# Transformer block: feed-forward, causal self-attention and cross-attention with split float products

A Trainium2 kernel in raw Bass, and a series of changes to it. Each change is traced through the code, then its result is given.

The kernel runs a feed-forward stage, then causal self-attention, then cross-attention, with every engine walking one fixed plan of attention items in program order. Each float operand of a split product is stored as a rounded high part and a low remainder, and `PASSES` multiplies high by high, high by low and low by high. Projections of both attention stages and the `R` and `T` transposes share two PSUM banks through `Banks`: a product waits until its bank has been read, raises `psum`, and its reader raises `read`. Self-attention runs in 16 slots per batch whose fills come from `FIRST_FILLS`, `FILLS`, `LAST_BATCH_FILLS` and `LAST_FILLS`, while `EARLY` inserts cross-attention items before or behind the last slots. Buffers placed with `at` reuse bytes of earlier stages, and semaphores listed in `done` hand those bytes over.

## The inputs

The reference program's inputs, by name, type and shape:

~~~text
x: float32 [8, 224, 512]
ctx_1024: float32 [8, 750, 512]
mask_BxS_bf0: bool [8, 224]
L0_xattn_sa_wqkv: float32 [512, 1536]
L0_xattn_sa_wproj: float32 [512, 512]
L0_xattn_sa_bproj: float32 [512]
L0_xattn_ed_wkv: float32 [512, 1024]
L0_xattn_ed_wq: float32 [512, 512]
L0_xattn_ed_wproj: float32 [512, 512]
L0_xattn_ed_bproj: float32 [512]
L0_xattn_ff_w1: float32 [512, 2048]
L0_xattn_ff_b1: float32 [2048]
L0_xattn_ff_w2: float32 [2048, 512]
L0_xattn_ff_b2: float32 [512]
L0_xattn_ln1_g: float32 [512]
L0_xattn_ln1_b: float32 [512]
L0_xattn_ln2_g: float32 [512]
L0_xattn_ln2_b: float32 [512]
L0_xattn_ln3_g: float32 [512]
L0_xattn_ln3_b: float32 [512]
~~~

## The kernel

This version passes the check below. Parts that the changes do not touch are left out, as marked.

~~~python
from contextlib import ExitStack
import concourse.bass as bass
from concourse import mybir
ALU = mybir.AluOpType
ACT = mybir.ActivationFunctionType
AX_X = mybir.AxisListType.X
F32 = mybir.dt.float32
F32R = mybir.dt.float32r
U8 = mybir.dt.uint8
P = 128
LN_EPS = 1e-5
CTX_TILES = 6
MASKED = -1e30
HI, LO = 0, 1
PASSES = ((HI, HI), (HI, LO), (LO, HI))
class WeightSplitter:
    def __init__(self, units, stage, landed, hi_done, lo_done):
        self.units, self.stage, self.landed = units, stage, landed
        self.hi_done, self.lo_done = hi_done, lo_done
    def load(self, sp, first=0, last=None):
        depth = len(self.stage)
        for n, (src, _, _) in list(enumerate(self.units))[first:last]:
            if n >= depth:
                sp.wait_ge(self.lo_done, n - depth + 1)
            sp.dma_start(self.stage[n % depth], src).then_inc(self.landed[n % depth], 16)
    def round_hi(self, act, n):
        depth = len(self.stage)
        _, dst, view = self.units[n]
        act.wait_ge(self.landed[n % depth], 16 * (n // depth + 1))
        act.copy(dst[:, HI], view(self.stage[n % depth])).then_inc(self.hi_done, 1)
    def keep_lo(self, eng, n):
        _, dst, view = self.units[n]
        eng.wait_ge(self.hi_done, n + 1)
        eng.tensor_tensor(dst[:, LO], view(self.stage[n % len(self.stage)]), dst[:, HI].bitcast(F32),
                          ALU.subtract).then_inc(self.lo_done, 1)
def stored(tile):
    return tile
def by_heads(tile):
    return tile.rearrange("p k (g j d) -> p (k g) j d", j=4, d=32)
# ... lines 40 to 46 left out
class LayerNorm:
# ... lines 48 to 58 left out
    def statistics(self, dve, t, src):
        dve.bn_stats(self.stats[:, t, :], src).then_inc(self.stats_done, 1)
# ... lines 61 to 68 left out
    def inverse_root(self, pool, r):
        pool.wait_ge(self.eps_done, r + 1)
        pool.tensor_tensor(self.rstd[:], self.var_eps[:], self.neg_half[0:self.part, 0:self.tiles],
                           ALU.pow).then_inc(self.rstd_done, 1)
    def normalise(self, eng, r, t, src, dst):
        if t == 0:
            eng.wait_ge(self.rstd_done, r + 1)
        eng.tensor_scalar(dst, src, self.mean_var[:, t, 0:1], self.rstd[:, t:t + 1],
                          ALU.subtract, ALU.mult).then_inc(self.xhat_done, 1)
class Banks:
    def __init__(self, plan, psum, read):
# ... lines 80 to 97 left out
    def bank(self, key):
        return self.place[key][0]
# ... lines 100 to 103 left out
    def wait_psum(self, eng, key):
        bank, n = self.place[key]
        eng.wait_ge(self.psum[bank], n + 1)
    def wait_read(self, eng, key):
        bank, n = self.place[key]
        eng.wait_ge(self.read[bank], n + 1)
# ... lines 110 to 118 left out
FIRST_ROUNDED = {0: (3,), 2: (4,), 3: (5,), 5: (6,), 7: (7, 8, 9), 9: (10,), 11: (11, 12, 13), 13: (14,), 15: (15,)}
NEXT_ROUNDED = {5: (0,), 7: (1,), 8: (2,), 9: (3,), 11: (4,), 13: (5,), 15: (6, 7)}
def feed_forward(nc, top, cn, at, ps, weights, ctx_tokens, x, ff_w1, ff_b1, ff_w2, ff_b2, ed_bproj, ln_params, next_weights,
                 x_cols, cols, ffn_out):
    B, T, C = x.shape
    FF = ff_w1.shape[1]
    KT, HT, CH = C // P, FF // P, FF // C
    TOK = 2 * P
    HALVES = B * T // TOK
    RING = HT // 2
    groups = [(0,)] + [(h, h + 1) for h in range(1, HALVES, 2)]
    LAST = len(groups) - 1
    tiles = [[2 * h + t for h in halves for t in range(2)] for halves in groups]
    TILES = 2 * HALVES
# ... lines 133 to 135 left out
    def sem(name):
        return top.enter_context(nc.semaphore("ff_" + name))
    def sb(name, shape, dt, offset):
        return at("ff_" + name, shape, dt, offset)
# ... lines 140 to 169 left out
    FFN = len(units)
# ... lines 171 to 174 left out
    def place(h):
        return slice(TOK * ((h + 1) % 2), TOK * ((h + 1) % 2) + TOK)
    def tokens(g):
        return place(0) if g == 0 else slice(0, 2 * TOK)
    def width(g):
        return TOK * len(groups[g])
# ... lines 181 to 188 left out
    def store_columns(sp, h):
        sp.wait_ge(cols_written, h + 1)
        sp.dma_start(col_halves[h], xcol).then_inc(cols_stored, 16)
    def store_result(sp, n):
        sp.wait_ge(y_done, n + 1)
        sp.dma_start(ffn_rows[n], y[:, n % 2]).then_inc(y_stored[n % 2], 16)
    def sync(sp):
        load_x(sp, 0)
# ... lines 197 to 218 left out
        sp.wait_ge(cols_stored, 16 * HALVES)
        sp.wait_ge(ws.lo_done, len(units) - 2)
        sp.dma_start(cols["tile"], x_cols[0]).then_inc(cols["landed"], 16)
    def last_store(sp):
        for n in tiles[LAST]:
            store_result(sp, n)
    def gpsimd(pool):
        ident, ready = cn["ident"], cn["ident_ready"]
        pool.memset(ident[:], 0.0).then_inc(ready, 1)
        pool.wait_ge(ready, 1)
        pool.affine_select(out=ident[:], in_=ident[:], compare_op=ALU.not_equal, fill=1.0, base=0,
                           pattern=[[-1, P]], channel_multiplier=1).then_inc(ready, 1)
        pool.memset(cn["neg_half"][:], -0.5).then_inc(ready, 1)
        pool.memset(cn["one"][:], 1.0).then_inc(ready, 1)
        pool.wait_ge(ready, 4)
        ln.inverse_root(pool, 0)
        pool.wait_ge(ws.lo_done, 1)
        ws.keep_lo(pool, 1)
        for g in range(len(groups)):
            following = groups[g + 1] if g < LAST else ()
            for m in range(HT):
                i = HT * g + m
                pool.wait_ge(hhi_done, i + 1)
                pool.tensor_tensor(hT[:, LO, m % RING, 0:width(g)], hrelu[i % 2][:, 0:width(g)],
                                   hT[:, HI, m % RING, 0:width(g)].bitcast(F32), ALU.subtract).then_inc(hlo_done, 1)
                if following and m == 7:
                    ln.inverse_root(pool, following[0])
                if following and m == (15 if g == 0 else 11):
                    ln.inverse_root(pool, following[1])
    def scalar(act):
        def prepare(h):
            for k in range(KT):
                act.wait_ge(xT_psum, KT * h + (k | 1) + 1)
                if k == 0 and h > 0:
                    act.wait_ge(cols_written, h + 1)
                act.activation(xT_f32[:, k, place(h)], ps_x[:, k], ACT.Identity, bias=cn["columns"][:, 5 * KT + k:5 * KT + k + 1],
                               scale=cn["columns"][:, 4 * KT + k:4 * KT + k + 1]).then_inc(xf_ready, 1)
        for u in range(2):
            ws.round_hi(act, u)
        act.wait_ge(vec_psum, 1)
        act.copy(cn["columns"][:], ps_h[0][:, 0:6 * KT + HT]).then_inc(columns_ready, 1)
        act.wait_ge(columns_ready, 1)
        prepare(0)
        ws.round_hi(act, 2)
        for g in range(len(groups)):
            for m in range(HT):
                i = HT * g + m
                act.wait_ge(h_psum, i + 1)
                if i >= 2:
                    act.wait_ge(hlo_done, i - 1)
                act.activation(hrelu[i % 2][:, 0:width(g)], ps_h[i % 2][:, 0:width(g)], ACT.Relu,
                               bias=b1[:, m:m + 1]).then_inc(relu_done, 1)
                for u in rounded_behind(g, m):
                    ws.round_hi(act, u)
            if g < LAST:
                for h in groups[g + 1]:
                    prepare(h)
    def add_bias(dve, n, t):
        dve.wait_ge(y_psum, n + 1)
        if n >= 2:
            dve.wait_ge(y_stored[n % 2], 16 * (n // 2))
        dve.tensor_tensor(y[:, n % 2], ps_y[t], bias[:], ALU.add).then_inc(y_done, 1)
    def vector(dve):
# ... lines 282 to 295 left out
        def split(h, tiles_of):
            for k in tiles_of:
                dve.wait_ge(xf_ready, KT * h + k + 1)
                dve.tensor_copy(xT[:, HI, k, place(h)], xT_f32[:, k, place(h)]).then_inc(xhi_done, 1)
                dve.wait_ge(xhi_done, KT * h + k + 1)
                dve.tensor_tensor(xT[:, LO, k, place(h)], xT_f32[:, k, place(h)], xT[:, HI, k, place(h)].bitcast(F32),
                                  ALU.subtract).then_inc(xlo_done, 1)
        normalise(0)
        ws.keep_lo(dve, 0)
        split(0, range(KT))
        dve.wait_ge(ws.lo_done, 2)
        ws.keep_lo(dve, 2)
        copy_columns(0)
# ... lines 309 to 311 left out
        for g in range(len(groups)):
            following = groups[g + 1] if g < LAST else ()
            for m in range(HT):
                i = HT * g + m
                dve.wait_ge(relu_done, i + 1)
                dve.tensor_copy(hT[:, HI, m % RING, 0:width(g)], hrelu[i % 2][:, 0:width(g)]).then_inc(hhi_done, 1)
                for u in rounded_behind(g, m):
                    ws.keep_lo(dve, u)
# ... lines 320 to 331 left out
    def last_add(dve):
        for t, n in enumerate(tiles[LAST]):
            add_bias(dve, n, t)
    def result(pe, g, c, of):
        pe.wait_ge(hlo_done, HT * g + KT * c + KT)
        if g == 0:
            pe.wait_ge(ws.lo_done, split_units[2, c])
        if c == 0:
            pe.wait_ge(y_done, tiles[g][0])
# ... lines 341 to 347 left out
    def tensor(pe):
# ... lines 349 to 358 left out
        def hidden(g, c):
            if c == 0 and g > 0:
                pe.wait_ge(xlo_done, KT * (groups[g][-1] + 1))
            if g == 0:
                pe.wait_ge(ws.lo_done, split_units[1, c])
            for m in range(KT * c, KT * c + KT):
                i = HT * g + m
                if i >= 2:
                    pe.wait_ge(relu_done, i - 1)
                for k in range(KT):
                    if i == 0:
                        pe.wait_ge(xlo_done, k + 1)
                    for n, (a, b) in enumerate(PASSES):
                        mm = pe.matmul(ps_h[i % 2][:, 0:width(g)], w1[c][:, a, k, P * (m % KT):P * (m % KT + 1)],
# ... lines 373 to 397 left out
    def last_result(pe):
        result(pe, LAST, CH - 1, range(len(tiles[LAST])))
        pe.wait_ge(y_done, TILES - 2)
# ... lines 401 to 403 left out
def xattn_kernel(nc, x, ctx_in, mask, wqkv, wproj, bproj, ed_wkv, ed_wq, ed_wproj, ed_bproj,
                 ff_w1, ff_b1, ff_w2, ff_b2, ln1_g, ln1_b, ln2_g, ln2_b, ln3_g, ln3_b, out):
    B, T, C = x.shape
    FF = ff_w1.shape[1]
    KT = C // P
    ffn_out = nc.dram_tensor("ffn_out", (B * T, C), F32, kind="Internal").ap()
    res_out = nc.dram_tensor("res_out", (B, T, C), F32, kind="Internal").ap()
    q2_out = nc.dram_tensor("q2_out", (B, 2, KT, P, T), F32, kind="Internal").ap()
    col_rows = nc.dram_tensor("x_cols", (KT, P, B * T), F32, kind="Internal").ap()
    x_cols = col_rows.rearrange("k p (b t) -> b p k t", t=T)
    with ExitStack() as top:
        cn = {
            "ident": top.enter_context(nc.sbuf_tensor("ident", [P, P], F32)),
            "columns": top.enter_context(nc.sbuf_tensor("columns", [P, 6 * KT + FF // P], F32)),
            "one": top.enter_context(nc.sbuf_tensor("one", [P, 1], F32)),
            "neg_half": top.enter_context(nc.sbuf_tensor("neg_half", [P, 8], F32)),
            "ident_ready": top.enter_context(nc.semaphore("ident_ready")),
        }
        w_a = top.enter_context(nc.sbuf_tensor("w_a", [P, 2, KT, C], F32R))
        w_b_place = nc.sbuf_base
        w_b = top.enter_context(nc.sbuf_tensor("w_b", [P, 2, KT, C], F32R))
        w_staged = nc.alloc_sbuf_tensor_at("w_staged", [P, 2, KT, C], F32, offset=w_b_place)
        ctx_tokens = top.enter_context(nc.sbuf_tensor("ctx_tokens", [P, CTX_TILES, C], F32))
        ctx_landed = top.enter_context(nc.semaphore("ctx_landed"))
        cols = {"tile": ctx_tokens[:, 0:2].rearrange("p a c -> p (a c)")[:, 0:KT * T].rearrange("p (k t) -> p k t", k=KT),
                "dram": col_rows, "landed": top.enter_context(nc.semaphore("cols_landed"))}
        base = nc.sbuf_base
        def at(name, shape, dt, offset):
            return nc.alloc_sbuf_tensor_at(name, shape, dt, offset=base + offset)
        w_c = at("w_c", [P, 2, KT, C], F32R, 22528)
        w_d = at("w_d", [P, 2, KT, C], F32R, 88064)
        ctx_ln = LayerNorm("ctx_ln", lambda n: top.enter_context(nc.semaphore(n)), at,
# ... lines 436 to 439 left out
        pair = top.enter_context(nc.psum_tensor("ps_pair", [P, 2, 512], F32))
        ps = [pair[:, 0], pair[:, 1], *(top.enter_context(nc.psum_tensor(f"ps_{i}", [P, 512], F32))[:] for i in range(2, 8))]
# ... lines 442 to 444 left out
        banks = Banks(plan, *([top.enter_context(nc.semaphore(f"acc_{n}{i}")) for i in range(2)] for n in ("psum", "read")))
# ... lines 446 to 486 left out
                        ff.last["tensor"](pe)
NEXT_CONTEXT = [-26, -31, -29]
NEXT_MEASURED = {-26: (2,), -25: (3,), -24: (4,), -23: (5,), -21: (0,), -20: (1,)}
LAST_MEASURED = 1
NEXT_NORMALISED = {-18: (0,), -17: (1,), -16: (2,), -15: (3,), -14: (4,), -13: (5,)}
STAGED_NEXT = -17
NEXT_ROUNDED_AT = [-4, -3, -2, -1]
BEFORE, BEHIND = 0, 1
def turned(m, a):
    return ("T", 0, m, a)
def turned_rest(m, a):
    return ("T_rest", 0, m, a)
def keys_of(G, a):
    return [("K", G, a, part) for part in range(2)]
def values_of(t):
    return [("V", 0, t, part) for part in range(2)]
def scores_of(first, last):
    return [("score", 0, u) for u in range(first, last)]
FIRST_IN_TURN = ("score", 0, 0)
EARLY = {
    (-14, BEHIND): [("pad",)],
    (-12, BEHIND): [turned(0, 0)],
    (-11, BEFORE): [turned_rest(0, 0)],
    (-11, BEHIND): [turned(1, 0)],
    (-10, BEFORE): [turned_rest(1, 0)],
    (-10, BEHIND): [turned(2, 0)],
    (-9, BEFORE): [turned_rest(2, 0)],
    (-9, BEHIND): [turned(3, 0)],
    (-8, BEFORE): [turned_rest(3, 0), ("context", 1, 0)],
    (-8, BEHIND): [turned(0, 1)],
    (-7, BEFORE): [turned_rest(0, 1)],
    (-7, BEHIND): [turned(1, 1)],
    (-6, BEFORE): [turned_rest(1, 1)],
    (-6, BEHIND): [turned(2, 1)],
    (-5, BEFORE): [turned_rest(2, 1)],
    (-5, BEHIND): [turned(3, 1)],
    (-4, BEFORE): [turned_rest(3, 1), ("context", 1, 1)],
    (1, BEHIND): keys_of(0, 0),
    (2, BEHIND): [("K_rest", 0, 0)],
    (3, BEHIND): keys_of(0, 1),
    (4, BEHIND): [("K_rest", 0, 1)],
    (6, BEFORE): [("queries", 0), *values_of(0)],
    (7, BEFORE): values_of(1),
    (11, BEHIND): keys_of(1, 0),
    (12, BEHIND): [("K_rest", 1, 0), ("statistics", 1, 0), ("statistics", 1, 1)],
    (13, BEHIND): [*keys_of(1, 1), ("statistics", 1, 2), ("statistics", 1, 3)],
    (15, BEHIND): [("K_rest", 1, 1), ("statistics", 1, 4), ("statistics", 1, 5), ("queries", 1), ("ones",), ("weights",)],
}
def plan_attention(B):
    other = plan_cross_attention(B)
    start = other.index(FIRST_IN_TURN)
    early = [item for slot in EARLY.values() for item in slot]
    assert set(early) >= set(other[:start])
    items = []
    for item in plan_self_attention(B):
        if item[0] == "other_stage":
            items += [("ca",) + o for o in EARLY.get(item[1:], ())]
        else:
            items.append(("sa",) + item)
# ... lines 546 to 548 left out
class Stage:
    def __init__(self, sync, gpsimd, scalar, vector, tensor, last=None, done=None):
        self.sync, self.gpsimd, self.scalar, self.vector, self.tensor = sync, gpsimd, scalar, vector, tensor
        self.last = last
        self.done = done
    def wait(self, eng, *names):
        for name in names:
            what, n = self.done[name]
            if name in ("outputs", "queries", "values"):
                what.wait_psum(eng, n)
            else:
                eng.wait_ge(what, n)
LAG = 2
ROUNDED = "TRQKY"
FILLS = {0: [("Y", -2, 1)], 1: [("Y", -2, 2)], 2: [("V", 0, 0)], 3: [("V", 0, 1)], 4: [("Y", -2, 3)], 5: [("P", -1, 0)],
         6: [("Q", 1, 0)], 7: [("P", -1, 1)], 8: [("K", 1, 0)], 9: [("Q", 1, 1)], 10: [("K", 1, 1)], 11: [("Q", 1, 2)],
         12: [("K", 1, 2), ("R", -1, 0)], 13: [("Q", 1, 3), ("R", -1, 1)], 14: [("K", 1, 3)], 15: [("Y", -1, 0)]}
LAST_FILLS = {0: [("Y", -2, 3)], 4: [("P", -1, 0)], 5: [("P", -1, 1)],
              10: [("R", -1, 0), ("R", -1, 1)], 12: [("Y", -1, 0)], 13: [("Y", -1, 1)], 14: [("Y", -1, 2), ("Y", -1, 3)]}
LAST_BATCH_FILLS = {0: [("Y", -2, 1)], 1: [("Y", -2, 2)], 2: [("V", 0, 0)], 3: [("V", 0, 1)], 4: [("Y", -2, 3)], 5: [("P", -1, 0)],
                    6: [("P", -1, 1)], 11: [("R", -1, 0)], 12: [("R", -1, 1)], 13: [("Y", -1, 0)], 14: [("Y", -1, 1)], 15: [("Y", -1, 2)]}
Y_WEIGHTS = [3, 5]
FIRST_FILLS = {0: [("Q", 0, 2)], 1: [("K", 0, 2)], 2: [("Q", 0, 3)], 3: [("K", 0, 3)]}
def plan_self_attention(B):
    def after(name, b, m):
        read = [] if name == "P" else [(name + "_read", b, m)]
        rest = {"P": [("P_add", b, m)], "V": [], "R": [("R_split", b, m)]}.get(name, [("split", name, b, m)])
        if (name, m) == ("P", 1):
            rest += [("variance", b), ("finish", b)]
        if (name, m) == ("Y", 3):
            rest.append(("store_queries", b))
        return read, rest
    slots = 16 * B + 16
    reads, rests = ({n: [] for n in range(slots + 4)} for _ in range(2))
    items = [("start",)]
    for m in range(2):
        items += [("T", 0, m), ("T_split", 0, m)]
    items.append(("load_columns", 1))
    for name, m in (("Q", 0), ("K", 0), ("Q", 1), ("K", 1), ("V", 0), ("V", 1)):
        read, rest = after(name, 0, m)
# ... lines 589 to 591 left out
    for n in range(slots):
# ... lines 593 to 603 left out
        G = (n - LAG - 4) // 4
# ... lines 605 to 609 left out
            rests[n + 2].append(("scale_lo", G))
        if b >= B - 1:
            items.append(("other_stage", n - 16 * B, BEFORE))
        if n < 4:
            fill = FIRST_FILLS[n]
        else:
            fill = [(name, b + d, m) for name, d, m in (FILLS[i] if b < B - 1 else (LAST_BATCH_FILLS if b < B else LAST_FILLS).get(i, []))
                    if 0 <= b + d < B and not (name == "V" and b == 0)]
        for name, c, m in fill:
            items.append((name, c, m))
            read, rest = after(name, c, m)
            reads[n + 1] += read
            rests[n + 1] += rest
        if b + 1 < B:
            if i in (3, 4):
                items.append(("T", b + 1, i - 3))
                rests[n + 1].append(("T_split", b + 1, i - 3))
            if i == 6 and b + 2 < B:
                items.append(("load_columns", b + 2))
            if i == 14:
                items.append(("masks", b + 1))
        normalised = (10, 11) if b < B - 1 else (9, 10) if b < B else (9, 9)
        items += [("normalise", b - 1, t) for t in range(2) if i == normalised[t] and 0 <= b - 1 < B]
        if i == 11 and 0 <= b - 1 < B:
            items.append(("store", b - 1))
        if n in Y_WEIGHTS:
            u = Y_WEIGHTS.index(n)
            items.append(("round_y", u))
# ... lines 638 to 644 left out
        left = n - 16 * B
        if left in NEXT_ROUNDED_AT:
            u = NEXT_ROUNDED_AT.index(left)
            items.append(("round_next", u))
# ... lines 649 to 656 left out
def self_attention(nc, top, cn, at, ps, banks, plan, w, w_staged, ctx_tokens, ctx_landed, ctx_ln, ctx_in, x, x_cols, cols, mask, bproj,
                   ed_wq, ed_wkv, ff, ffn_out, res_out, q2_out):
    B, T, C = x.shape
    KT = C // P
    H, HD, GH = 16, 32, 4
    TQ = T // 2
    SCALE = float(C) ** -0.5
    STACK = {"Q": (HI, LO, HI), "K": (HI, HI, LO)}
    KS = 3 * HD
    STACKED = 16 * 3
    TILES = 3
    def sem(name):
        return top.enter_context(nc.semaphore("sa_" + name))
    def sb(name, shape, dt, offset):
        return at("sa_" + name, shape, dt, offset)
# ... lines 672 to 726 left out
    def bank(item):
        return banks.bank(("sa",) + item)
    def wait_psum(eng, item):
        banks.wait_psum(eng, ("sa",) + item)
    def wait_read(eng, item):
        banks.wait_read(eng, ("sa",) + item)
    def wait_tile_read(eng, item):
        i, n = tile[item]
        eng.wait_ge(tile_read[i], n + 1)
# ... lines 736 to 739 left out
    def f_tile(item):
        t = f32[:, tile[item][0]]
        return t[:, 0:2 * T].rearrange("p (k t) -> p k t", k=2) if item[0] in "TR" else t[:, 0:T]
# ... lines 743 to 748 left out
    def tokens(a, b):
        return a[b].rearrange("(t p) c -> p t c", p=TQ)
    def load_mask(sp, b):
        sp.dma_start(mask_u8[:], mask[b].partition_broadcast(TQ)).then_inc(mask_landed, 16)
    def load_residual(sp, b):
        sp.dma_start(res[:], tokens(x, b)).then_inc(res_landed, 16)
    def load_ffn(sp, b):
        sp.dma_start(fin[:], tokens(ffn_tokens, b)).then_inc(fin_landed, 16)
    def sync(sp, item):
        name = item[0]
        if name == "start":
            ff.wait(sp, "hidden")
            load_mask(sp, 0)
            ff.wait(sp, "weights")
            ws.load(sp)
        if name == "stage_next":
            wait_psum(sp, ("K", B - 1, KT - 1))
            ws_next.load(sp)
        if name == "load_columns":
            b = item[1]
            sp.wait_ge(t_read, 2 * b)
            sp.dma_start(tin, x_cols[b]).then_inc(cols["landed"], 16)
        if name == "split" and item[1] in "QK":
            _, n, b, m = item
# ... lines 773 to 781 left out
        if name == "load_residual":
            if item[1] == 0:
                ff.wait(sp, "stored_0", "stored_1")
                sp.dma_start(bias[:], bproj.partition_broadcast(TQ)).then_inc(bias_landed, 16)
            else:
# ... lines 787 to 789 left out
        if name == "store":
            b = item[1]
            sp.wait_ge(fin_done, b + 1)
            sp.dma_start(tokens(res_out, b), fin[:]).then_inc(res_stored, 16)
        if name == "load_ffn":
            if item[1] > 0:
                sp.wait_ge(res_stored, 16 * item[1])
            load_ffn(sp, item[1])
        if name == "store_queries":
            b = item[1]
            wait_tile_read(sp, ("Y", b, KT - 1))
            for half in (HI, LO):
                sp.dma_start(q2_out[b, half].rearrange("k p t -> p k t"), yT[:, half].bitcast(F32))\
                    .then_inc(y_stored, 16)
        if name == "next_context":
            part = item[1]
            if part == 0:
                sp.wait_ge(t_read, 2 * B)
            else:
                sp.wait_ge(ws.lo_done, 2)
            sp.dma_start(ctx[:, 2 * part:2 * part + 2],
                         ctx_in[0].rearrange("(p t) c -> p t c", t=CTX_TILES)[:, 2 * part:2 * part + 2])\
                .then_inc(first_landed[part], 16)
    def gpsimd(pool, item):
        name = item[0]
        if name == "start":
            ff.wait(pool, "hidden")
            pool.memset(causal[:], 0.0).then_inc(causal_ready, 1)
            pool.wait_ge(causal_ready, 1)
            pool.affine_select(out=causal[:], in_=causal[:], compare_op=ALU.is_ge, fill=MASKED, base=0,
                               pattern=[[TQ, 2], [-1, T]], channel_multiplier=1).then_inc(causal_ready, 1)
            pool.wait_ge(causal_ready, 2)
        if name == "split":
            _, n, b, m = item
            wait_read(pool, item[1:])
            G = KT * b + m
            if n in "QK" and G >= 2:
                pool.wait_ge(stacked[n][(G - 2) % KT], STACKED * ((G - 2) // KT + 1))
            if n == "Y" and m == 0 and b > 0:
                pool.wait_ge(y_stored, 32 * b)
            split_exactly(pool, cn["one"], rounded(item[1:], HI), rounded(item[1:], LO), f_tile(item[1:]),
                          hi_done, hi_count[item[1:]]).then_inc(tile_read[tile[item[1:]][0]], 1)
        if name == "masks":
            b = item[1]
            pool.wait_ge(mask_ready, b + 1)
            row = masks[:, b % 2, 0]
            pool.tensor_tensor(masks[:, b % 2, 1], causal[:, 1], row, ALU.add).then_inc(mask_half, 1)
            pool.wait_ge(mask_half, b + 1)
            pool.tensor_tensor(row, causal[:, 0], row, ALU.add).then_inc(masks_ready, 1)
        if name == "add_bias":
            b = item[1]
            if b == 0:
                pool.wait_ge(bias_landed, 16)
            pool.wait_ge(res_landed, 16 * (b + 1))
            for t in range(2):
                pool.tensor_tensor(res[:, t], res[:, t], bias[:], ALU.add).then_inc(bias_added, 1)
        if name == "variance":
            ln2.inverse_root(pool, item[1])
        if name == "keep_next":
            ws_next.keep_lo(pool, item[1])
        if name == "next_statistics" and item[1] == LAST_MEASURED:
            ctx_ln.inverse_root(pool, 0)
        if name == "next_normalise":
            ctx_ln.normalise(pool, 0, item[1], ctx[:, item[1]], ctx[:, item[1]])
        if name == "finish":
            b = item[1]
            pool.wait_ge(fin_landed, 16 * (b + 1))
            for t in range(2):
                wait_read(pool, ("P", b, t))
            pool.tensor_tensor(fin[:], res[:], fin[:], ALU.add).then_inc(fin_done, 1)
    def scalar(act, item):
# ... lines 861 to 870 left out
        if name == "sums_read":
            G = item[1]
            act.wait_ge(o_psum, G + 1)
            act.copy(rinv_T[:, G % 2], ps_o[G % 2][:, T:2 * T]).then_inc(rinvT_done, 1)
        if name == "scale_hi":
            G = item[1]
            act.wait_ge(of_done, G + 1)
            if G % KT == 0 and G > 0:
                wait_psum(act, ("P", G // KT - 1, 1))
            act.copy(oT[:, HI, G % KT], of[:, G % 2]).then_inc(ohi_done, 1)
        if name == "round_y":
            ws.round_hi(act, item[1])
        if name == "round_next":
            if item[1] == 0:
                wait_psum(act, ("Q", B - 1, KT - 1))
            if item[1] >= 2:
                act.wait_ge(ws_next.lo_done, item[1] - 1)
            ws_next.round_hi(act, item[1])
        if name == "T":
# ... lines 890 to 921 left out
    def vector(dve, item):
# ... lines 923 to 944 left out
        if name == "recip":
            G = item[1]
# ... lines 947 to 951 left out
        if name == "scale":
            G = item[1]
# ... lines 954 to 958 left out
        if name == "scale_lo":
            G = item[1]
            dve.wait_ge(ohi_done, G + 1)
            dve.tensor_tensor(oT[:, LO, G % KT], of[:, G % 2], oT[:, HI, G % KT].bitcast(F32),
                              ALU.subtract).then_inc(olo_done, 1)
        if name in ("T_split", "R_split"):
            what = (name[0],) + item[1:]
# ... lines 966 to 969 left out
            else:
                wait_read(dve, what)
                if what[1] > 0 and what[2] == 0:
                    wait_psum(dve, ("Y", what[1] - 1, KT - 1))
            dve.tensor_copy(rounded(what, HI), f_tile(what)).then_inc(thi_done, 1)
            dve.wait_ge(thi_done, thi_count[what])
            dve.tensor_tensor(rounded(what, LO), f_tile(what), rounded(what, HI).bitcast(F32),
                              ALU.subtract).then_inc(tile_read[tile[what][0]], 1)
        if name == "keep_y":
            ws.keep_lo(dve, item[1])
# ... lines 980 to 1004 left out
    def tensor(pe, item):
# ... lines 1006 to 1028 left out
        if name == "value":
            G = item[1]
# ... lines 1031 to 1033 left out
            else:
                ff.wait(pe, "results")
            pe.wait_ge(recip_done, G + 1)
            for q in range(2):
# ... lines 1038 to 1067 left out
        else:
            src, wt = (xT, w["v"]) if name == "V" else (oT, w["p"])
            if name == "P" and m == 0:
                pe.wait_ge(olo_done, KT * (b + 1))
            mm = product(pe, a[0:TQ, :], lambda c, k: src[:, c, k, TQ * m:TQ * (m + 1)],
                         lambda c, k: wt[:, c, k, :])
        mm.then_inc(banks.psum[bank(item)], 1)
    return Stage(sync, gpsimd, scalar, vector, tensor, done={
                     "outputs": (banks, ("sa", "P", B - 1, 1)), "queries": (banks, ("sa", "Y", B - 1, KT - 1)),
                     "values": (banks, ("sa", "V", B - 1, 1)), "masked": (masks_ready, B),
                     "query_stacks": (stacked["Q"][KT - 1], STACKED * B), "key_stacks": (stacked["K"][KT - 1], STACKED * B), "maxima": (max_done, H * B), "probabilities": (probT_done, H * B),
                     "scaled": (of_done, KT * B), "value_products": (o_psum, KT * B), "results": (fin_done, B),
                     "results_stored": (res_stored, 16), "key_weights": (ws_next.lo_done, 2), "value_weights": (ws_next.lo_done, 4), "queries_stored": (y_stored, 32)})
SLOTS = 12
NORMALISE = (1, 3, 5, 7, 9, 10)
LAST_D = 4
LAST_E = {0: ((5, 2, 1, 0), (6, 2, 1, 1), (8, 2, 1, 2), (9, 2, 1, 3)),
          1: ((5, 1, 0, 0), (6, 1, 1, 0)),
          2: ((5, 1, 0, 1), (6, 1, 1, 1), (8, 1, 0, 2), (9, 1, 1, 2)),
          3: ((7, 1, 0, 3), (7, 1, 1, 3))}
VECTOR_SUMS = {3: (2,), 2: (1, 2), 1: (1,)}
STATISTICS = ((0, 5), (0, 7), (0, 9), (0, 11), (1, 0), (1, 1))
def plan_cross_attention(B):
    NG = 4 * B
    items, late = [], []
    for s in range(-1, NG + 4):
        g, b = s % 4, s // 4
        fill = {i: [] for i in range(SLOTS)}
        def put(slots, item, there):
            for part, i in enumerate(slots):
# ... lines 1098 to 1165 left out
def score_numbers(plan):
    users = [item for item in plan if item[0] in ("score", "M")]
    return {item: n for n, item in enumerate(users)}
def cross_attention(nc, top, cn, at, ps, banks, plan, wk, wv, ctx_tile, ctx_landed, ln, sa, ctx_in, ed_wproj, res_out, q2_out,
                    out):
    B, T, C = out.shape
    J = ctx_in.shape[1]
    KT = C // P
    HD, GH = 32, 4
    H = C // HD
    TQ = T // 2
    NT = CTX_TILES
    JT = J // NT
    JH = J // 2
    JP = JH + 1
    STACK_Q, STACK_K = (HI, LO, HI), (HI, HI, LO)
    KS = 3 * HD
    KM = KS + 2
    STACKED_K, STACKED_Q, STACKED_M = 16 * 3, 16 * 3, 16 * 2
    UNITS, SCORES, PAIRS, SUMS, XT = 12, 16, 3, 5, 8
    def sem(name):
        return top.enter_context(nc.semaphore("ca_" + name))
    def sb(name, shape, dt, offset):
        return at("ca_" + name, shape, dt, offset)
# ... lines 1190 to 1219 left out
    def acc_of(*product):
        return ps_acc[banks.bank(("ca",) + product)]
    def acc_psum(*product):
        return banks.psum[banks.bank(("ca",) + product)]
    def acc_read(*product):
        return banks.read[banks.bank(("ca",) + product)]
    def wait_acc_psum(eng, *product):
        banks.wait_psum(eng, ("ca",) + product)
    def wait_acc_read(eng, *product):
        banks.wait_read(eng, ("ca",) + product)
    def tokens(a, b):
        return a[b].rearrange("(t p) c -> p t c", p=TQ)
    def context_low(eng, b, m, a):
        wait_acc_read(eng, "T", b, m, a)
        eng.tensor_tensor(xT[:, LO, m, a, 0:JH], xT_f32[:, m, a, 0:JH],
                          xT[:, HI, m, a, 0:JH].bitcast(F32), ALU.subtract).then_inc(xlo_done, 1)
    def sums_of(G, pair):
        return SUMS * G + 2 * pair + 1
    def by_vector(G, u):
        return u // GH in VECTOR_SUMS.get(KT * B - G, ())
    def sync(sp, item):
        name = item[0]
        if name == "weights":
            sa.wait(sp, "queries")
            wp_rows = ed_wproj.rearrange("(k p) n -> p k n", p=P)
            sp.dma_start(wp_tiles[0][:], wp_rows[:, 0:3]).then_inc(wp_landed, 16)
            sp.dma_start(wp_tiles[1][:], wp_rows[:, 3:KT]).then_inc(wp_landed, 16)
        if name == "queries":
            G = item[1]
            b, g = G // KT, G % KT
            if G == 0:
                sa.wait(sp, "outputs", "scaled")
            if g == 0:
                what, n = sa.done["queries_stored"]
# ... lines 1254 to 1259 left out
        if name == "K_rest" and item[2] == 1:
            G = item[1]
# ... lines 1262 to 1264 left out
            if G == 0:
                sa.wait(sp, "value_products", "maxima")
            if G >= KT:
                sp.wait_ge(p_psum, UNITS * (G - KT + 1))
# ... lines 1269 to 1271 left out
        if name == "M":
            G = item[1]
# ... lines 1274 to 1283 left out
        if name == "result":
# ... lines 1285 to 1289 left out
            if b == 0:
                what, n = sa.done["queries_stored"]
                sp.wait_ge(what, n * B)
            sp.dma_start(res[:], tokens(res_out, b)).then_inc(res_landed, 16)
# ... lines 1294 to 1299 left out
            for m in range(2):
                wait_acc_read(sp, "E", b, m)
            sp.dma_start(tokens(out, b), res[:]).then_inc(out_stored, 16)
    def gpsimd(pool, item):
        name = item[0]
        if name == "pad":
            sa.wait(pool, "values", "query_stacks", "key_stacks")
            pool.memset(xT[:, :, :, :, JH:JP].bitcast(F32), 0.0).then_inc(constants_ready, 1)
            pool.wait_ge(constants_ready, 1)
        if name == "ones":
            what, n = sa.done["queries_stored"]
            pool.wait_ge(what, n * B)
            sa.wait(pool, "maxima", "value_products")
            pool.memset(ones[:], 1.0).then_inc(constants_ready, 1)
            pool.wait_ge(constants_ready, 2)
            pool.memset(k_stack[KS:KM].bitcast(F32), 1.0).then_inc(constants_ready, 1)
            pool.wait_ge(constants_ready, 3)
        if name == "sum" and not by_vector(*item[1:]):
            _, G, u = item
            pair, total = u // GH, partial[:]
            half = lambda a: probT[pair][0:JT, :, a]
            if G == 0 and pair == 0:
                what, n = sa.done["results_stored"]
                pool.wait_ge(what, n * B)
            pool.wait_ge(exp_done, UNITS * G + u + 1)
            if pair == 0:
                if G >= 1:
                    pool.wait_ge(d_psum, G)
                pool.tensor_tensor(total, half(0), half(1), ALU.add).then_inc(partial_done, 1)
            else:
                for a in range(2):
                    pool.wait_ge(partial_done, sums_of(G, pair - 1) + a)
                    pool.tensor_tensor(total, total, half(a), ALU.add).then_inc(partial_done, 1)
        if name == "T_rest" and item[1] > 0:
            context_low(pool, *item[1:])
        if name == "statistics" and item[2] == NT - 1:
            ln.inverse_root(pool, item[1])
    def scalar(act, item):
        name = item[0]
        if name == "prob":
            _, G, u = item
            step = PAIRS * G + u // GH
            act.wait_ge(p_psum, UNITS * G + u + 1)
            if u % GH == 0 and step >= PAIRS:
                act.wait_ge(value_done, step - PAIRS + 1)
                act.wait_ge(partial_done, sums_of(G - 1, u // GH))
            if (G, u) == (0, 0):
                sa.wait(act, "results")
                what, n = sa.done["queries_stored"]
                act.wait_ge(what, n * B)
            act.activation(probT[u // GH][0:JT, u % GH].rearrange("p a t -> p (a t)"),
                           ps_p[u % 2][0:JT, 0:2 * T], ACT.Exp).then_inc(exp_done, 1)
        if name == "normalise":
            _, b, t = item
            if t == 0:
                act.wait_ge(shift_done, b)
            act.activation(xs[:, t], xs[:, t], ACT.Identity, bias=shift[:, t:t + 1], scale=ln.rstd[:, t:t + 1])\
                .then_inc(ln.xhat_done, 1)
        if name == "M":
            G, n = item[1], s_place[item]
            act.wait_ge(s_psum, n + 1)
            if G > 0:
                act.wait_ge(m_stacked, STACKED_M * G)
            else:
                what, count = sa.done["queries_stored"]
                act.wait_ge(what, count * B)
            act.copy(mrow[:, HI], ps_s[n % 3][0:GH, 0:T]).then_inc(mhi_done, 1)
        if name not in ("K", "V", "T"):
            return
        if name in ("K", "V") and item[-1] == 0:
            return
        product = item if name == "T" else item[:3]
        acc = acc_of(*product)
        wait_acc_psum(act, *product)
        if name == "K":
            _, G, a, _ = item
            if a == 0 and G > 0:
                act.wait_ge(k_stacked[(G - 1) % KT], STACKED_K * ((G - 1) // KT + 1))
            act.copy(keys[:, HI, a], acc[:, 0:JP]).then_inc(khi_done, 1)
        if name == "V":
            _, b, t, _ = item
            act.copy(v[b % 2][:, t], acc[0:JT, :]).then_inc(acc_read(*product), 1)
        if name == "T":
            _, b, m, a = item
            if (b, m, a) == (0, 0, 0):
                sa.wait(act, "values", "masked", "query_stacks", "key_stacks")
            act.activation(xT[:, HI, m, a, 0:JH], acc[:, 0:JH], ACT.Identity,
                           bias=cn["columns"][:, 3 * KT + m:3 * KT + m + 1],
                           scale=cn["columns"][:, 2 * KT + m:2 * KT + m + 1]).then_inc(xhi_done, 1)
            act.activation(xT_f32[:, m, a, 0:JH], acc[:, 0:JH], ACT.Identity,
                           bias=cn["columns"][:, 3 * KT + m:3 * KT + m + 1],
                           scale=cn["columns"][:, 2 * KT + m:2 * KT + m + 1]).then_inc(acc_read(*product), 1)
    def vector(dve, item):
# ... lines 1393 to 1409 left out
        if name == "negate":
            G = item[1]
# ... lines 1412 to 1425 left out
        if name == "M":
            G, n = item[1], s_place[item]
            dve.wait_ge(mhi_done, G + 1)
            dve.tensor_tensor(mrow[:, LO], ps_s[n % 3][0:GH, 0:T], mrow[:, HI].bitcast(F32),
                              ALU.subtract).then_inc(s_read, 1)
        if name == "D":
            G = item[1]
# ... lines 1433 to 1436 left out
            if G == 0:
                what, n = sa.done["results_stored"]
                dve.wait_ge(what, n * B)
            parts = 2 if G == KT * B - 1 else 1
            for i in range(parts):
# ... lines 1442 to 1444 left out
                dve.tensor_tensor(oT[b % 2][:, g, t], ps_o[:, t], oT[b % 2][:, g, t], ALU.mult).then_inc(o_read, 1)
        if name == "K_rest":
            _, G, a = item
            dve.wait_ge(khi_done, 2 * G + a + 1)
            dve.tensor_tensor(keys[:, LO, a], acc_of("K", G, a)[:, 0:JP], keys[:, HI, a].bitcast(F32),
                              ALU.subtract).then_inc(acc_read("K", G, a), 1)
        if name == "T_rest" and item[1] == 0:
            context_low(dve, *item[1:])
        if name == "E_rest":
            _, b, m = item
            wait_acc_psum(dve, "E", b, m)
            dve.wait_ge(res_landed, 16 * (b + 1))
            dve.tensor_tensor(res[:, m], acc_of("E", b, m)[0:TQ, :], res[:, m], ALU.add)\
                .then_inc(acc_read("E", b, m), 1)
    def half_product(pe, part, acc, lhs, rhs):
        for k in (2 * part, 2 * part + 1):
            for i, (a, b) in enumerate(PASSES):
                mm = pe.matmul(acc, lhs(a, k), rhs(b, k), start=(k, i) == (0, 0), stop=(k, i) == (3, 2))
        return mm
    def tensor(pe, item):
        name = item[0]
        if name == "prob":
            _, G, u = item
            n, h, pair = UNITS * G + u, GH * (G % KT) + u % GH, u // GH
            if n == 0:
                sa.wait(pe, "maxima")
                pe.wait_ge(constants_ready, 3)
            if u == 0:
# ... lines 1473 to 1481 left out
        if name == "score":
# ... lines 1483 to 1488 left out
            if n == 0:
                sa.wait(pe, "probabilities", "scaled")
            if n >= 3:
                pe.wait_ge(s_read, n - 2)
# ... lines 1493 to 1517 left out
        if name == "D":
            G = item[1]
# ... lines 1520 to 1529 left out
        acc = acc_of(*product)
        if name == "T" or item[-1] == 0:
            banks.wait_free(pe, ("ca",) + product)
        if name == "K":
            _, G, a, part = item
            b, g = G // KT, G % KT
            if (G, a, part) == (0, 0, 0):
                sa.wait(pe, "key_weights")
            if (g, part) == (0, 0):
                pe.wait_ge(xlo_done, XT * b + XT // 2 * (a + 1))
                pe.wait_ge(constants_ready, 1)
            mm = half_product(pe, part, acc[:, 0:JP], lambda c, k: wk[:, c, k, P * g:P * (g + 1)],
                              lambda c, k: xT[:, c, k, a, :])
        if name == "V":
            _, b, t, part = item
            if (b, t, part) == (0, 0, 0):
                sa.wait(pe, "value_weights")
            mm = half_product(pe, part, acc[0:JT, :],
                              lambda c, k: xT[:, c, k, t // 3, JT * (t % 3):JT * (t % 3 + 1)],
                              lambda c, k: wv[:, c, k, :])
        if name == "T":
            _, b, m, a = item
            if m == 0:
# ... lines 1553 to 1569 left out
_PRE = "L0_xattn_"
_INS = ["x", "ctx_1024", "mask_BxS_bf0"] + [_PRE + n for n in (
    "sa_wqkv", "sa_wproj", "sa_bproj", "ed_wkv", "ed_wq", "ed_wproj", "ed_bproj", "ff_w1", "ff_b1", "ff_w2", "ff_b2",
    "ln1_g", "ln1_b", "ln2_g", "ln2_b", "ln3_g", "ln3_b")]
def kernel(**inputs):
# ... lines 1575 to 1580 left out
    for name in _INS:
        a = _np.ascontiguousarray(inputs[name])
        arrays[f"in_{name}_dram"] = a
        args.append(nc.dram_tensor(f"in_{name}_dram", a.shape, _mybir.dt.from_np(a.dtype), kind="ExternalInput").ap())
    out = nc.dram_tensor("out_0_dram", inputs["x"].shape, _mybir.dt.float32, kind="ExternalOutput").ap()
# ... lines 1586 to 1589 left out
~~~

## The check

Each version is built for the chip and then run in the instruction-level simulator with its race detector on. The run must end, and the outputs must be finite and agree with the reference within bounds. A version can fail by a data race (a PSUM bank conflict among them), a semaphore race, a deadlock, NaN or inf, wrong values, a read of memory that it has not written, or a refusal by the build. The simulator fills memory that was never written with NaN and refuses most reads of bytes that still belong to an earlier tile.

## Change 1, to the kernel above

This one passes the check and is taken as given; later changes start from it.

~~~diff
--- before.py
+++ after.py
@@ -490,7 +490,7 @@
 LAST_MEASURED = 1
 NEXT_NORMALISED = {-18: (0,), -17: (1,), -16: (2,), -15: (3,), -14: (4,), -13: (5,)}
 STAGED_NEXT = -17
-NEXT_ROUNDED_AT = [-4, -3, -2, -1]
+NEXT_ROUNDED_AT = [-11, -10, -9, -8]
 BEFORE, BEHIND = 0, 1
 def turned(m, a):
     return ("T", 0, m, a)
@@ -504,8 +504,7 @@
     return [("score", 0, u) for u in range(first, last)]
 FIRST_IN_TURN = ("score", 0, 0)
 EARLY = {
-    (-14, BEHIND): [("pad",)],
-    (-12, BEHIND): [turned(0, 0)],
+    (-12, BEHIND): [("pad",), turned(0, 0)],
     (-11, BEFORE): [turned_rest(0, 0)],
     (-11, BEHIND): [turned(1, 0)],
     (-10, BEFORE): [turned_rest(1, 0)],
@@ -521,10 +520,10 @@
     (-5, BEFORE): [turned_rest(2, 1)],
     (-5, BEHIND): [turned(3, 1)],
     (-4, BEFORE): [turned_rest(3, 1), ("context", 1, 1)],
-    (1, BEHIND): keys_of(0, 0),
-    (2, BEHIND): [("K_rest", 0, 0)],
-    (3, BEHIND): keys_of(0, 1),
-    (4, BEHIND): [("K_rest", 0, 1)],
+    (-4, BEHIND): keys_of(0, 0),
+    (-3, BEHIND): [("K_rest", 0, 0)],
+    (1, BEHIND): keys_of(0, 1),
+    (2, BEHIND): [("K_rest", 0, 1)],
     (6, BEFORE): [("queries", 0), *values_of(0)],
     (7, BEFORE): values_of(1),
     (11, BEHIND): keys_of(1, 0),
@@ -1077,7 +1076,7 @@
                      "values": (banks, ("sa", "V", B - 1, 1)), "masked": (masks_ready, B),
                      "query_stacks": (stacked["Q"][KT - 1], STACKED * B), "key_stacks": (stacked["K"][KT - 1], STACKED * B), "maxima": (max_done, H * B), "probabilities": (probT_done, H * B),
                      "scaled": (of_done, KT * B), "value_products": (o_psum, KT * B), "results": (fin_done, B),
-                     "results_stored": (res_stored, 16), "key_weights": (ws_next.lo_done, 2), "value_weights": (ws_next.lo_done, 4), "queries_stored": (y_stored, 32)})
+                     "results_stored": (res_stored, 16), "queries_stored": (y_stored, 32)})
 SLOTS = 12
 NORMALISE = (1, 3, 5, 7, 9, 10)
 LAST_D = 4
@@ -1533,8 +1532,6 @@
         if name == "K":
             _, G, a, part = item
             b, g = G // KT, G % KT
-            if (G, a, part) == (0, 0, 0):
-                sa.wait(pe, "key_weights")
             if (g, part) == (0, 0):
                 pe.wait_ge(xlo_done, XT * b + XT // 2 * (a + 1))
                 pe.wait_ge(constants_ready, 1)
@@ -1542,8 +1539,6 @@
                               lambda c, k: xT[:, c, k, a, :])
         if name == "V":
             _, b, t, part = item
-            if (b, t, part) == (0, 0, 0):
-                sa.wait(pe, "value_weights")
             mm = half_product(pe, part, acc[0:JT, :],
                               lambda c, k: xT[:, c, k, t // 3, JT * (t % 3):JT * (t % 3 + 1)],
                               lambda c, k: wv[:, c, k, :])
~~~

## Change 2, on top of change 1

~~~diff
--- before.py
+++ after.py
@@ -565,7 +565,7 @@
 LAST_FILLS = {0: [("Y", -2, 3)], 4: [("P", -1, 0)], 5: [("P", -1, 1)],
               10: [("R", -1, 0), ("R", -1, 1)], 12: [("Y", -1, 0)], 13: [("Y", -1, 1)], 14: [("Y", -1, 2), ("Y", -1, 3)]}
 LAST_BATCH_FILLS = {0: [("Y", -2, 1)], 1: [("Y", -2, 2)], 2: [("V", 0, 0)], 3: [("V", 0, 1)], 4: [("Y", -2, 3)], 5: [("P", -1, 0)],
-                    6: [("P", -1, 1)], 11: [("R", -1, 0)], 12: [("R", -1, 1)], 13: [("Y", -1, 0)], 14: [("Y", -1, 1)], 15: [("Y", -1, 2)]}
+                    6: [("P", -1, 1)], 11: [("R", -1, 0), ("R", -1, 1)], 13: [("Y", -1, 0)], 14: [("Y", -1, 1)], 15: [("Y", -1, 2)]}
 Y_WEIGHTS = [3, 5]
 FIRST_FILLS = {0: [("Q", 0, 2)], 1: [("K", 0, 2)], 2: [("Q", 0, 3)], 3: [("K", 0, 3)]}
 def plan_self_attention(B):
~~~

The change moves `("R", -1, 1)` in `LAST_BATCH_FILLS` from slot 12 to slot 11, beside `("R", -1, 0)`. Two things are to be checked: whether both `R` products and the `T` product of `turned(3, 1)` can each get a bank from `banks` given where the scalar engine's reads stand, and whether the `f32` tile that each `R` fills has been released through `tile_read`.

Slot 11 of batch B-1 is -5 in the numbering of `EARLY`. PE's order there becomes `("R", B-2, 0)`, `("R", B-2, 1)`, and then, from `(-5, BEHIND)`, `turned(3, 1)`, the product `("T", 0, 3, 1)`. `Banks` receives two semaphores of each kind, `for i in range(2)`, so there are two banks. `after` gives each `R` an `R_read`, and `reads[n + 1] += read` puts both reads in slot -4. The scalar engine handles `T` in place: `wait_acc_psum(act, *product)` stands in slot -5.

Both banks therefore hold an unread `R` when PE reaches `T`. Its `banks.wait_free(pe, ("ca",) + product)` needs one `R_read`, whichever bank `T` has. That read lies behind the `T` item in the scalar engine's order. The scalar engine stands at `T`, waiting for the `psum` count that only this PE product raises. The circle is closed: three products, two banks, no read between them.

The `f32` tiles are not reached. They number `TILES = 3`, and both `R_read` items that fill them lie behind the stop.

Verdict: it deadlocks.

Result: the version deadlocked.

~~~text
DeadlockException: Deadlock detected!
simulate(): machine quiescent with 22 timeline(s) still parked — deadlock:
  core 0 I-13417: parked on DeviceAcquire { device: Engine { engine: PE, component: WAIT_STAGE }, role: OTHER, parts: DeviceParts { mask: 65535, mode: 0 } }
  core 0 I-13417: parked on SemWait { wait: SyncWait { sync_type: semaphore, id: 141, ant_name: Some("acc_read1"), wait_mode: sem_ge_imm, wait_value: Some(69), wait_reg: None }, receive_overhead_ns: 29 }
  core 0 I-13418: parked on DeviceAcquire { device: Engine { engine: PE, component: WAIT_STAGE }, role: OTHER, parts: DeviceParts { mask: 65535, mode: 0 } }
  core 0 I-13419: parked on DeviceAcquire { device: Engine { engine: PE, component: WAIT_STAGE }, role: OTHER, parts: DeviceParts { mask: 65535, mode: 0 } }
[cut]
~~~

## Change 3, on top of change 1

~~~diff
--- before.py
+++ after.py
@@ -1302,7 +1302,7 @@
     def gpsimd(pool, item):
         name = item[0]
         if name == "pad":
-            sa.wait(pool, "values", "query_stacks", "key_stacks")
+            sa.wait(pool, "values")
             pool.memset(xT[:, :, :, :, JH:JP].bitcast(F32), 0.0).then_inc(constants_ready, 1)
             pool.wait_ge(constants_ready, 1)
         if name == "ones":
@@ -1329,8 +1329,6 @@
                 for a in range(2):
                     pool.wait_ge(partial_done, sums_of(G, pair - 1) + a)
                     pool.tensor_tensor(total, total, half(a), ALU.add).then_inc(partial_done, 1)
-        if name == "T_rest" and item[1] > 0:
-            context_low(pool, *item[1:])
         if name == "statistics" and item[2] == NT - 1:
             ln.inverse_root(pool, item[1])
     def scalar(act, item):
@@ -1447,8 +1445,11 @@
             dve.wait_ge(khi_done, 2 * G + a + 1)
             dve.tensor_tensor(keys[:, LO, a], acc_of("K", G, a)[:, 0:JP], keys[:, HI, a].bitcast(F32),
                               ALU.subtract).then_inc(acc_read("K", G, a), 1)
-        if name == "T_rest" and item[1] == 0:
-            context_low(dve, *item[1:])
+        if name == "T_rest":
+            _, b, m, a = item
+            wait_acc_read(dve, "T", b, m, a)
+            dve.tensor_tensor(xT[:, LO, m, a, 0:JH], xT_f32[:, m, a, 0:JH],
+                              xT[:, HI, m, a, 0:JH].bitcast(F32), ALU.subtract).then_inc(xlo_done, 1)
         if name == "E_rest":
             _, b, m = item
             wait_acc_psum(dve, "E", b, m)
~~~

The change drops `query_stacks` and `key_stacks` from the `pad` wait and runs `T_rest` of every batch on the vector engine. Two things are to be checked: whether the `pad` memset of `xT` touches only bytes that no outstanding stacking DMA still reads, and whether the vector engine's order lets each `T_rest` raise `xlo_done` without a circular wait on PE or the scalar engine.

The printed users of cross-attention's `xT` name what its bytes served before: the scalar engine's first write waits for `"values", "masked", "query_stacks", "key_stacks"`. Stacking DMAs read the rounded Q and K rows, and each group raises its semaphore by `STACKED = 16 * 3`. The Trainium skill's DMA page says that only the full count shows all data has moved.

After the diff `pad` waits only for `values`, a PE `V` product made from self-attention's `xT` and `w["v"]`, which reads no stack. Pool's own guard is `stacked[n][(G - 2) % KT]`. With `KT` 4, its last wait on `stacked["Q"][3]` is at G = 4(B-1)+1, for 48(B-1). The last batch's group 3 brings that count to 48B, and Pool never waits for it. The memset can write zeros under a DMA still reading those rows. The K stack lost its wait in the same way.

Moving `T_rest` leaves batch 0 on the vector engine with the same wait, subtraction and `xlo_done` increment. Only later batches move, and `pad` at `(-12, BEHIND)` comes before them all, so the unordered write is met first.

Verdict: it fails with a data race.

Result: the version failed with a data race.

~~~text
RaceCondition: Single-core race (core 0)
WRITE(ca_xT_105) without proper synchronization with prior op READ(sa_rows_82) that updates sa_Q_stacked3 to 368, but this WRITE only waited on sa_Q_stacked3 >= 336. The prior op is SDMA packets on HWDGE queue of SP (qSPDynamicHW) engines 0,1,2,3,4,5,6,7,8,9,10,11,12,13,14,15 (#299 on engine 0).
Prior Instruction I-643 :  SP DMACopy out=[dt.float32@sa_Q_stack_83_set+117376:[[3584, 32], [224, 4], [1, 224]]] in=[dt.float32@sa_rows_82_set+672:[[1792, 128], [1, 1], [1, 224]]] queue=qSPDynamicHW mode=Copy oob_is_err=True cce_op=AluOpType.bypass single_packet=False ant_dge_precooked=False  update:S[sa_Q_stacked3]+=16
Current Instruction I-1851 :  PL Memset wait:S[acc_psum0]>=64 out=[dt.float32@ca_xT_105_set+375:[[6016, 128], [376, 16]]] mode=Const constant=0  update:S[ca_constants_ready]++1
~~~

## Change 4, on top of change 1

~~~diff
--- before.py
+++ after.py
@@ -562,10 +562,8 @@
 FILLS = {0: [("Y", -2, 1)], 1: [("Y", -2, 2)], 2: [("V", 0, 0)], 3: [("V", 0, 1)], 4: [("Y", -2, 3)], 5: [("P", -1, 0)],
          6: [("Q", 1, 0)], 7: [("P", -1, 1)], 8: [("K", 1, 0)], 9: [("Q", 1, 1)], 10: [("K", 1, 1)], 11: [("Q", 1, 2)],
          12: [("K", 1, 2), ("R", -1, 0)], 13: [("Q", 1, 3), ("R", -1, 1)], 14: [("K", 1, 3)], 15: [("Y", -1, 0)]}
-LAST_FILLS = {0: [("Y", -2, 3)], 4: [("P", -1, 0)], 5: [("P", -1, 1)],
+LAST_FILLS = {0: [("Y", -2, 1)], 1: [("Y", -2, 2)], 2: [("Y", -2, 3)], 4: [("P", -1, 0)], 5: [("P", -1, 1)],
               10: [("R", -1, 0), ("R", -1, 1)], 12: [("Y", -1, 0)], 13: [("Y", -1, 1)], 14: [("Y", -1, 2), ("Y", -1, 3)]}
-LAST_BATCH_FILLS = {0: [("Y", -2, 1)], 1: [("Y", -2, 2)], 2: [("V", 0, 0)], 3: [("V", 0, 1)], 4: [("Y", -2, 3)], 5: [("P", -1, 0)],
-                    6: [("P", -1, 1)], 11: [("R", -1, 0)], 12: [("R", -1, 1)], 13: [("Y", -1, 0)], 14: [("Y", -1, 1)], 15: [("Y", -1, 2)]}
 Y_WEIGHTS = [3, 5]
 FIRST_FILLS = {0: [("Q", 0, 2)], 1: [("K", 0, 2)], 2: [("Q", 0, 3)], 3: [("K", 0, 3)]}
 def plan_self_attention(B):
@@ -578,6 +576,9 @@
             rest.append(("store_queries", b))
         return read, rest
     slots = 16 * B + 16
+    NEXT_STATISTICS = {16 * (B - 1) + i: t for i, t in NEXT_MEASURED.items()}
+    NEXT_NORMALISE = {16 * (B - 1) + i: t for i, t in NEXT_NORMALISED.items()}
+    NEXT_WEIGHTS = [16 * (B - 1) + i for i in (-1, 0, 3, 4)]
     reads, rests = ({n: [] for n in range(slots + 4)} for _ in range(2))
     items = [("start",)]
     for m in range(2):
@@ -612,7 +613,7 @@
         if n < 4:
             fill = FIRST_FILLS[n]
         else:
-            fill = [(name, b + d, m) for name, d, m in (FILLS[i] if b < B - 1 else (LAST_BATCH_FILLS if b < B else LAST_FILLS).get(i, []))
+            fill = [(name, b + d, m) for name, d, m in (FILLS[i] if b < B else LAST_FILLS.get(i, []))
                     if 0 <= b + d < B and not (name == "V" and b == 0)]
         for name, c, m in fill:
             items.append((name, c, m))
~~~

The change removes `LAST_BATCH_FILLS`, uses `FILLS` for the last batch, adds two `Y` products to `LAST_FILLS`, and defines three slot tables. Two things are to be checked: whether the moved `R` and `Y` products and the `EARLY` `T` and `K` products can share `banks` without a circular wait, and whether `P_add` and `variance` for B-2 precede `normalise` at slots 9 and 10.

With `FILLS` in batch B-1, entries with d = 1 drop out by `0 <= b + d < B`. In `EARLY` numbering this leaves, from -11 on, `P` of B-2 at -11 and -9, `R` at -4 and -3, and `Y` 0 at -1; `LAST_FILLS` adds `Y` 1, 2, 3 at 0, 1, 2. `EARLY` adds one `T` behind each slot from -12 to -5, and `K` behind -4 and 1. No slot from -12 to 2 holds more than one fill and one early product.

With two banks in turn, each product needs the read of the one two before it. `T` 2,0 behind -10 follows `P` 0, whose `P_add` is in slot -10. `R` 1 needs `R` 0, read in slot -3; `Y` 0 needs `K`, freed by `K_rest` behind -3; `K` behind 1 needs `Y` 1, read in slot 1. In these slots no read stands in a later slot than the product that needs it.

`("P", -1, 1)` is at slot 7, so `rests[n + 1]` puts `P_add` and `variance` in slot 8. `normalise` follows at 9 and 10, and `R` at 12. The three tables are only assigned.

Verdict: it passes the check.

Result: the version passed the check.
